# A change to a kernel

A Trainium2 kernel in raw Bass. Each change is traced through the code before it is run; then its result is given, and at the end why.

## The inputs

From the reference program:

~~~python
kernel_name = 'mk_sandwich_d1_jaxref_r4_83e46d'
_drawn_inputs = setup_inputs
def setup_inputs(seed: int=0):
    np.random.seed(seed)
    _w = jnp.asarray
    def _L0_attn_setup():
        import jax, jax.numpy as jnp
        import numpy as np
        D_MODEL = 256
        NUM_HEADS = 16
        HEAD_DIM = D_MODEL // NUM_HEADS
        key = jax.random.key(seed)
        ks = jax.random.split(key, 5)
        B, S = (1, 1024)
        scale = 0.02
        return {'x': jax.random.normal(ks[0], (B, S, D_MODEL), dtype=jnp.float32), 'w_q': jax.random.normal(ks[1], (D_MODEL, D_MODEL), dtype=jnp.float32) * scale, 'w_k': jax.random.normal(ks[2], (D_MODEL, D_MODEL), dtype=jnp.float32) * scale, 'w_v': jax.random.normal(ks[3], (D_MODEL, D_MODEL), dtype=jnp.float32) * scale, 'w_o': jax.random.normal(ks[4], (D_MODEL, D_MODEL), dtype=jnp.float32) * scale}
    _L0_attn_in = _L0_attn_setup()
    def _L0_ffn_setup():
        import jax, jax.numpy as jnp
        import numpy as np
        DIM = 256
        def _reference_tuple_inner(x, W_r, W_k, W_v, mu_r, mu_k):
            B, T, C = x.shape
            x_prev = jnp.concatenate([jnp.zeros((B, 1, C), x.dtype), x[:, :-1, :]], axis=1)
            xr = mu_r * x + (1.0 - mu_r) * x_prev
            xk = mu_k * x + (1.0 - mu_k) * x_prev
            r = jax.nn.sigmoid(jnp.einsum('btc,dc->btd', xr, W_r))
            k = jnp.einsum('btc,dc->btd', xk, W_k)
            k_act = jnp.square(jax.nn.relu(k))
            out = r * jnp.einsum('btc,dc->btd', k_act, W_v)
            new_state = x[:, -1, :]
            return (out, new_state)
        key = jax.random.key(seed)
        ks = jax.random.split(key, 6)
        B, T, C = (8, 512, DIM)
        x = jax.random.normal(ks[0], (B, T, C), dtype=jnp.float32)
        s = 1.0 / np.sqrt(C)
        W_r = jax.random.uniform(ks[1], (C, C), jnp.float32, -s, s)
        W_k = jax.random.uniform(ks[2], (C, C), jnp.float32, -s, s)
        W_v = jax.random.uniform(ks[3], (C, C), jnp.float32, -s, s)
        mu_r = jax.random.uniform(ks[4], (C,), jnp.float32)
        mu_k = jax.random.uniform(ks[5], (C,), jnp.float32)
        return {'x': x, 'W_r': W_r, 'W_k': W_k, 'W_v': W_v, 'mu_r': mu_r, 'mu_k': mu_k}
    _L0_ffn_in = _L0_ffn_setup()
    _d = {'L0_attn_x': _L0_attn_in['x'], 'L0_attn_w_q': _L0_attn_in['w_q'], 'L0_attn_w_k': _L0_attn_in['w_k'], 'L0_attn_w_v': _L0_attn_in['w_v'], 'L0_attn_w_o': _L0_attn_in['w_o'], 'L0_ffn_W_r': _L0_ffn_in['W_r'], 'L0_ffn_W_k': _L0_ffn_in['W_k'], 'L0_ffn_W_v': _L0_ffn_in['W_v'], 'L0_ffn_mu_r': _L0_ffn_in['mu_r'], 'L0_ffn_mu_k': _L0_ffn_in['mu_k']}
    _x0 = _d['L0_attn_x']
    _d['L0_attn_x'] = jax.random.normal(jax.random.fold_in(jax.random.key(seed), 1), (8, 1024, 256), dtype=_x0.dtype)
    del _x0
    return _d
def setup_inputs(seed=0):
    import zlib
    import numpy as np
    out = dict(_drawn_inputs(seed))
    spreads = {}
    factors = {}
    for name, (base, spread) in spreads.items():
        noise = np.random.default_rng([zlib.crc32(name.encode()), seed]).standard_normal(out[name].shape)
        drawn = base * np.exp(spread * noise) if base else spread * noise
        out[name] = jnp.asarray(drawn.astype(out[name].dtype))
    for name, factor in factors.items():
        out[name] = (out[name] * factor).astype(out[name].dtype)
    return out
~~~

## The kernel

This version passes the check below. Parts that the changes do not touch are left out, as marked.

~~~python
from contextlib import ExitStack
import collections
import itertools
import concourse.bass as bass
import numpy as np
from concourse import mybir
F32 = mybir.dt.float32
F32R = mybir.dt.float32r
BF16 = mybir.dt.bfloat16
I32 = mybir.dt.int32
ALU = mybir.AluOpType
ACT = mybir.ActivationFunctionType
AX = mybir.AxisListType
B, S, D, H = 8, 1024, 256, 16
# ... lines 15 to 19 left out
Q_RUNS = ((0, 0, 2), (2, 1, 1))
K_RUNS = ((0, 0, 1), (1, 0, 2))
ROWS, SHIFT = 50, 48
W_NAMES = ("wq", "wk", "wv", "wo", "wkf", "wvf", "wr")
class Engine:
    def __init__(self, sem):
        self.sem, self.n, self.queue = sem, 0, []
    def op(self, fn, *waits):
        self.n += 1
        self.queue.append((fn, waits, self.sem, 1))
        return (self.sem, self.n)
    def last(self):
        return (self.sem, self.n)
    def quiet(self, fn, *waits):
        self.queue.append((fn, waits, None, 0))
    def dma(self, fn, counter, *waits):
        counter[1] += 16
        self.queue.append((fn, waits, counter[0], 16))
        return (counter[0], counter[1])
def sandwich_kernel(nc, x, wpack, consts, out):
    with ExitStack() as ctx:
        def sb(name, shape, dt=F32):
            return ctx.enter_context(nc.sbuf_tensor(name, shape, dt))
        def sem(name):
            return ctx.enter_context(nc.semaphore(name))
# ... lines 45 to 50 left out
        half = sb("half", [128, 8])
        xA = sb("xA", [128, 8, 256])
# ... lines 53 to 55 left out
        Bf = [sb(f"B{i}", [128, 1024], F32R) for i in range(2)]
# ... lines 57 to 60 left out
        T = [sb(f"T{i}", [128, 512]) for i in range(2)]
# ... lines 62 to 65 left out
        QS = [sb(f"QS{i}", [128, 2, 1024], F32R) for i in range(4)]
        KS = [sb(f"KS{i}", [128, 2, 1024], F32R) for i in range(4)]
        PT = [sb(f"PT{i}", [128, 4, 512]) for i in range(2)]
        V = [sb(f"V{i}", [128, 8, 16, 17]) for i in range(2)]
        st = sb("st", [128, 8, 6])
        mv = sb("mv", [128, 8, 2])
# ... lines 72 to 83 left out
        PO = ctx.enter_context(nc.psum_tensor("O", [128, 512], F32))
        PM = [ctx.enter_context(nc.psum_tensor(f"M{i}", [128, 512], F32)) for i in range(3)]
        pe, act, dve, pool = (Engine(sem(f"s_{n}")) for n in ("pe", "act", "dve", "pool"))
        sp = Engine(None)
        s_const = [sem("s_const"), 0]
        s_w = [[sem(f"s_w{i}"), 0] for i in range(4)]
        s_xa = [[sem(f"s_xa{i}"), 0] for i in range(2)]
        s_xb = [[sem(f"s_xb{i}"), 0] for i in range(2)]
# ... lines 92 to 98 stand in the diff
        g_pe, g_dve, g_sp = sem("g_pe"), sem("g_dve"), sem("g_sp")
        state = {"xA_read": None, "qk_read": None, "ln1": {}}
        x_here = {}
        def load_xa(b):
            for g in range(2):
                x_here[b, g] = sp.dma(lambda e, g=g: e.dma_start(
                    xA[:, 4 * g:4 * g + 4, :], x[b, g * 512:g * 512 + 512, :].rearrange("(t p) c -> p t c", p=128)),
# ... lines 106 to 108 left out
        def load_weights(eng, dst, *names):
            n, k = W_NAMES.index(names[0]), len(names)
            tok = eng.dma(lambda e: e.dma_start(dst[:, 0:512 * k], wpack[:, 512 * n:512 * (n + k)]), s_w[n // 2])
            for m, name in enumerate(names):
                stage[name] = (dst[:, 512 * m:512 * m + 512], tok)
        load_xa(0)
        wide = CC[:, :, :, :].rearrange("p m y r -> p (m y r)")
        wide_here = act.dma(lambda e: e.dma_start(wide, wpack[:, 3588:4612]), s_wide)
        load_weights(act, A, "wq", "wk")
        sp.dma(lambda e: e.dma_start(ident[:, :], consts[:, 0:128]), s_const)
        sp.dma(lambda e: e.dma_start(mask[:, :], consts[:, 128:256]), s_const)
        c_here = sp.dma(lambda e: e.dma_start(mu[:, :], wpack[:, 3584:3588]), s_const)
        pool.op(lambda e: e.memset(ones[:, :], 1.0))
        half_set = pool.op(lambda e: e.memset(half[:, :], -0.5))
        lines = [pool.op(lambda e, i=i: e.memset(PT[i][0:2, :, :], 1.0 - i)) for i in range(2)]
# ... lines 124 to 133 stand in the diff
                tk["On_read"] = pe.op(lambda e: e.matmul(PS[1][:, 0, :], On[:, 0:128], On[:, :], start=True, stop=True),
                                      on_set)
        for i in range(2):
            v_ones = dve.op(lambda e, i=i: e.memset(V[i][:, :, :, 16:17], 1.0))
        tk = {"acc_free": dve.op(lambda e: e.memset(PO[:, :], 1.0))}
        bank_free, freed_at = [[], [], []], [-9, -9, -9]
        waiting = []
        tile, took, now = [[], []], [0.0, 0.0], [None, None]
        step_now = [-9]
        resting = []
        class Block:
            cost, banks = 2, 1
            def __init__(self, chain, half, ready, done, queued=(), tokens=None):
                self.chain, self.half, self.ready, self.done = chain, half, ready, done
                self.seen, self.queued, self.tokens = None, queued, tokens
        class Turn:
            cost, banks = 1, 1
            def __init__(self, chain, src, ready, done, tokens=None):
                self.chain, self.src, self.ready, self.done = chain, src, ready, done
                self.seen, self.queued, self.tokens = None, (), tokens
        def until_rest(work):
            for said in work or ():
                if said == REST:
                    resting.append(work)
                    return
        freed = itertools.count()
        freed_as = [-1, -1, -1]
        def free_bank(k, d):
            bank_free[k] = [d]
            freed_at[k], freed_as[k] = step_now[0], next(freed)
        def choose(age):
            behind = set()
            banks = [k for k in range(3) if bank_free[k] is not None and step_now[0] >= freed_at[k] + age]
            banks.sort(key=lambda k: freed_as[k])
            for block in waiting:
                if block.chain not in behind and block.seen is not None and step_now[0] >= block.seen + age \
                        and len(banks) >= block.banks and all(key in tk for key in block.queued):
                    if isinstance(block, Turn) and now[0] is not None and now[0].tokens == block.tokens is not None:
                        return None
                    waiting.remove(block)
                    block.bank = banks[:block.banks]
                    block.waits = [(*block.ready(), *bank_free[k]) for k in block.bank]
                    for k in block.bank:
                        bank_free[k] = None
                    return block
                behind.add(block.chain)
            return None
        def queue(ops, *waits):
            return [(cost, fn, waits if k == 0 else ()) for k, (cost, fn) in enumerate(ops)]
        def turn(block):
            k, = block.bank
            for t in range(4):
                fn = lambda e, t=t: e.transpose(PM[k][:, t * 128:t * 128 + 128], block.src(t), ident[:, :])
                if t < 3:
                    pe.quiet(fn, *(block.waits[0] if t == 0 else ()))
                else:
                    p = pe.op(fn)
            until_rest(block.done(k, PM[k], p))
        def begin(age, turns):
            took[:] = 0.0, 0.0
            block = choose(age)
# ... lines 195 to 198 left out
            if now[0] is not None:
                tile[0] = queue(now[0].half(PM[now[0].bank[0]], 0), *now[0].waits[0])
# ... lines 201 to 203 left out
        def emit(limit0, limit1, ends):
            while True:
# ... lines 206 to 209 left out
                cost, fn, waits = tile[a].pop(0)
                took[a] += cost
                if tile[a]:
                    pe.quiet(fn, *waits)
                else:
                    ends[a] = pe.op(fn, *waits)
        def step_part(age, turns):
# ... lines 217 to 224 left out
            if ends[1] is not None:
                block = now[1]
# ... lines 227 to 229 left out
        def pump(left, age=1, between=None):
            for block in waiting:
                if block.seen is None and block.ready() is not None:
                    block.seen = step_now[0]
            need = sum(block.cost for block in waiting) + bool(tile[0] or tile[1])
# ... lines 235 to 242 left out
        def run_all():
            while waiting or tile[0] or tile[1] or now[0] or resting:
                pump(0, 0)
                again, resting[:] = resting[:], []
                for work in again:
                    until_rest(work)
        def rows_of(a):
            return slice(64 * a, 64 * a + 64) if a < 2 else slice(0, 128)
        def feature_half(name, mt, moving):
            n = W_NAMES.index(name)
            def half(m, a):
                rows, out = rows_of(a), []
                for k, (c, (i, j)) in enumerate(itertools.product(range(2), TERMS)):
                    w = (WH, WL)[i][rows, n, c, mt * 128:mt * 128 + 128]
                    out.append((.216, lambda e, k=k, w=w, v=moving(j, c, rows): e.matmul(
                        m[:, :], w, v, start=(a != 1 and k == 0), stop=(a != 0 and k == 5))))
                return out
            return half
        def token_half(name, still):
            n = W_NAMES.index(name)
            def half(m, a):
                rows, out = rows_of(a), []
                for k, (t, c, (i, j)) in enumerate(itertools.product(range(2), range(2), TERMS)):
                    w = (WH, WL)[j][rows, n, c, :]
                    out.append((.117, lambda e, k=k, t=t, w=w, v=still(i, c, t, rows): e.matmul(
                        m[:, t * 256:t * 256 + 256], v, w, start=(a != 1 and k == 0),
                        stop=(a != 0 and k % 6 == 5), skip_group_check=True)))
                return out
            return half
# ... lines 272 to 278 left out
        copier = ["act"]
        def side():
            return dve if copier[0] == "act" else pool
        def copy(dst, src, *waits):
            if copier[0] == "act":
                return act.op(lambda e: e.activation(dst, src, ACT.Copy), *waits)
            return dve.op(lambda e: e.tensor_copy(dst, src), *waits)
        v_ready = {}
        v_read = {}
        here = {}
# ... lines 289 to 293 left out
        def ln1_stats(b, g):
            ts = range(4 * g, 4 * g + 4)
            toks = [dve.op(lambda e, t=t: e.bn_stats(st[:, t, :], xA[:, t, :]), x_here[b, g]) for t in ts]
            for t, k in zip(ts, toks):
                d = dve.op(lambda e, t=t: e.bn_aggr(mv[:, t, :], st[:, t, :]), k)
            cols = slice(4 * g, 4 * g + 4)
            p = pool.op(lambda e, cols=cols: e.tensor_scalar(ve[:, cols], mv[:, cols, 1], EPS, None, ALU.add),
# ... lines 301 to 309 stand in the diff
            def ready():
                return (state["ln1"][b, g], c_here) if (b, g) in state["ln1"] else None
            def done(k, m, p):
                cols = slice(g * 512, g * 512 + 512)
                state["xA_read"] = p
                d = copy(xnT[0][:, c, cols], m[:, :], p, state["qk_read"])
                d = dve.op(lambda e: e.tensor_tensor(xnT[1][:, c, cols], m[:, :], xnT[0][:, c, cols].bitcast(F32),
                                                     ALU.subtract), d)
                free_bank(k, d)
                xnt_ready[b, c, g] = d
            return Turn("ahead", lambda t: xA[:, 4 * g + t, c * 128:c * 128 + 128], ready, done, g)
# ... lines 321 to 325 left out
        def p_qk(b, i, mt, n):
            cols = slice(n * 512, n * 512 + 512)
            def done(k, m, p):
                state["qk_read"] = p
                u = i if b else next(sent) % 3
                hi, lo = parts[u]
                h = copy(hi.bitcast(F32R), m[:, :], p, *part_read[u])
                d = dve.op(lambda e: e.tensor_tensor(lo.bitcast(F32R), m[:, :], hi, ALU.subtract), h)
                free_bank(k, d)
                for j in range(2):
                    dst = scr[i, 8 * mt:8 * mt + 8, i ^ j ^ 1, :, cols]
                    tok = sp.dma(lambda e, j=j, dst=dst: e.dma_start(dst, parts[u][j]), s_scr[u],
                                 (h, d)[j], *scr_read.get(mt, []))
                part_read[u] = [tok]
                stored[b, mt, i, n] = tok
            return Block("ahead", feature_half(("wq", "wk")[i], mt, lambda j, c, rows: xnT[j][rows, c, cols]),
                         xnt_of(b, n, "wk"), done, tokens=n)
        def p_v(b, g):
            def still(i, c, t, rows):
                return xnT[i][rows, c, (2 * g + t) * 128:(2 * g + t) * 128 + 128]
            def done(k, m, p):
                d = copy(
                    V[b % 2][:, 2 * g:2 * g + 2, :, 0:16],
# ... lines 349 to 356 stand in the diff
            cols, dst = slice(n * 512, n * 512 + 512), (QS, KS)[i][0]
            def done(k, m, tok):
# ... lines 359 to 376 stand in the diff
                    still = Bf[j][rows, 512 * i + 256 * c + 128 * p:512 * i + 256 * c + 128 * p + 128]
                    out.append((.216, lambda e, k=k, still=still, v=xnT[l][rows, c, cols]: e.matmul(
# ... lines 379 to 385 stand in the diff
            for i in tensors:
                dst, runs = ((QS, Q_RUNS), (KS, K_RUNS))[i]
                waits = [stored[b, qd // 2, i, n] for n in halves] + [quad_done.get((b - 1, qd)), rows_all]
                for a, (slot, j, n) in itertools.product(range(2), runs):
                    tok = sp.dma(lambda e, i=i, dst=dst, a=a, slot=slot, j=j, n=n: e.dma_start(
                        dst[qd][64 * a + 16 * slot:64 * a + 16 * (slot + n), :, cols].bitcast(F32),
                        scr[i, 4 * qd + a:4 * qd + 4:2, j:j + n, :, cols].rearrange("h j r n -> (j r) h n")),
                        counter, *waits)
            for i, n in itertools.product(tensors, halves):
                here[b, qd, i, n] = [tok]
            scr_read[qd // 2] = (scr_read.get(qd // 2, []) + [tok])[-2:]
# ... lines 397 to 399 left out
        last_exp = {}
        def maxima(b, qd, hf):
            n = gen[0]
            gen[0] += 1
# ... lines 404 to 410 stand in the diff
                    rows = slice(64 * a, 64 * a + SHIFT)
                    if u >= 2:
                        e.wait_ge(g_dve, 19 * n + u - 1)
                    for kh in range(2):
                        ins = e.matmul(PS[u % 2][:, kh, :], QS[qd][rows, p, qt * 128:qt * 128 + 128],
                                       KS[qd][rows, p, kh * 512:kh * 512 + 512], start=True, stop=True)
# ... lines 417 to 421 left out
            rows = C16
            tmp = R16
            def on_dve(e):
# ... lines 425 to 433 left out
                e.wait_ge(g_dve, 19 * n + 17)
                e.tensor_copy(rows[:, 0, :].bitcast(F32R), tmp[:, 0, :]).then_inc(g_dve, 1)
                e.wait_ge(g_dve, 19 * n + 18)
                e.tensor_tensor(rows[:, 1, :].bitcast(F32R), tmp[:, 0, :], rows[:, 0, :], ALU.subtract)\
# ... lines 438 to 444 stand in the diff
                                .rearrange("a (q n) -> a q n", n=128), rows[row:row + 4, t, :]).then_inc(g_sp, 16)
            pe.queue.append((on_pe, "if", None, 0))
            dve.queue.append((on_dve, "if", None, 0))
            sp.queue.append((on_sp, "if", None, 0))
        exp_of, pv_of, s_of = {}, {}, {}
        steps = [(b, qd, hf, kt) for b in range(B) for hf in range(2) for qd in range(4) for kt in range(8)]
        def scores(i, *pairs):
            b, qd, hf, kt = steps[i]
# ... lines 453 to 459 stand in the diff
                    rows = slice(64 * a, 64 * a + ROWS)
                    fn = lambda e, p=p, a=a, rows=rows: e.matmul(
                        PS[p][:, a, :], KS[qd][rows, p, kt * 128:kt * 128 + 128],
                        QS[qd][rows, p, hf * 512:hf * 512 + 512], start=True, stop=True)
                    if a == 0:
                        pe.quiet(fn, *waits)
                    else:
                        s_of[i, p] = pe.op(fn)
                e_fn = lambda e, p=p: e.activation(PT[i % 2][:, 2 * p:2 * p + 2, :], PS[p][:, :, :], ACT.Exp,
# ... lines 469 to 471 left out
        def values(i):
            b, qd, hf, kt = steps[i]
            g = i // 8
            waits = [exp_of[i, 0], exp_of[i, 1], v_ready[b, kt // 2]]
            if kt == 0:
                waits.append(tk["acc_free"])
            for j in range(4):
                fn = lambda e, j=j: e.matmul(PO[32 * j:32 * j + 17, :], V[b % 2][:, kt, 4 * qd + j, :],
                                             PT[i % 2][:, j, :], start=(kt == 0), stop=(kt == 7))
                if j < 3:
                    pe.quiet(fn, *waits)
                    waits = []
                else:
                    pv_of[i] = pe.op(fn)
            v_read[b] = pv_of[i]
            quad_done[b, qd] = pv_of[i]
            if kt == 7:
                until_rest(quad(g, qd))
                if i == len(steps) - 1:
                    resting.insert(0, resting.pop())
        def quad(g, qd):
            if g == len(steps) // 8 - 1:
                yield from last_quad(g, qd)
                return
            at, half = T[g % 2], qd % 2
            view = at[:, :].rearrange("p (y r) -> p y r", r=32)
            d = act.op(lambda e: e.activation(On[:, :], PO[:, :], ACT.Copy), pv_of[8 * g + 7], tk.get("On_read"))
# ... lines 499 to 504 left out
            d = dve.op(lambda e: e.tensor_tensor(CC[:, qd // 2, :, 16 * half:16 * half + 16], view[:, :, 0:16], over,
                                                 ALU.mult), d, tk.get("CC_read"))
            tk["rec_read"] = tk["T", g % 2] = d
            if not half:
                return
            yield REST
            cols = slice(512 * (qd // 2), 512 * (qd // 2) + 512)
            d = dve.op(lambda e: e.transpose(at[:, :], CC[:, qd // 2, :, :].rearrange("p y r -> p (y r)")), d)
# ... lines 513 to 517 left out
        def last_quad(g, qd):
            at, half, parts_of = T[g % 2], qd % 2, [{}, {}]
# ... lines 520 to 551 left out
        def load_xb(u):
            b, hf = u // 2, u % 2
# ... lines 554 to 570 left out
        def normed(n, dst, src, *waits):
            return dve.op(lambda e: e.tensor_scalar(dst, src, mvh[:, n, 0:1], rsh[:, n:n + 1],
                                                    ALU.subtract, ALU.mult), *waits)
        def o_y(u, g):
            hf = u % 2
            def done(k, m, p):
# ... lines 577 to 605 left out
        def o_z(u, c):
            def done(k, m, p):
                d = copy(Z[:, c, 1:513], m[:, :], p, tk.get("Z_read"), *(part_read[2] if u == 0 else ()))
                free_bank(k, d)
                if u % 2 == 0:
                    d0 = dve.op(lambda e: e.memset(Z[:, c, 0:1], 0.0), tk.get("Z_read"))
                else:
                    d0 = dve.op(lambda e: e.tensor_copy(Z[:, c, 0:1], carry[:, c:c + 1]), tk["carry", c])
                tk["z", c] = [d, d0]
                if u == 2 * B - 1:
                    if c:
                        tk["A_read"] = p
                    last_mix(u, c)
                    return
                tk["carry", c] = dve.op(lambda e: e.tensor_copy(carry[:, c:c + 1], Z[:, c, 512:513]), d, d0)
                if c:
                    tk["A_read"] = p
                    yield from mix(u)
# ... lines 624 to 656 left out
        def last_mix(u, c):
            def mixed(c, out, col, *waits):
                diff = lent_last[c][1]
                return dve.op(lambda e: e.scalar_tensor_tensor(
                    out=out, in0=diff[:, :], scalar=mu[:, col + c:col + c + 1], in1=Z[:, c, 0:512],
                    op0=ALU.mult, op1=ALU.add), *waits)
# ... lines 663 to 682 left out
        def o_k(u, mt):
            def done(k, m, p):
                k1, r, f1 = borrow()
                if u == 2 * B - 1:
                    d = act.op(lambda e: e.activation(r[:, :], m[:, :], ACT.Relu), p, *f1)
                    free_bank(k, d)
                    tk["sq", mt] = k1, r, dve.op(lambda e: e.tensor_tensor(r[:, :], r[:, :], r[:, :], ALU.mult), d)
                    if mt:
                        for t in range(2):
                            k1, r, q = tk["sq", t]
                            tk["hi", t] = copy(C[0][:, t * 512:t * 512 + 512], r[:, :], q, p)
                        yield REST
                        for t in range(2):
                            k1, r, q = tk["sq", t]
                            cols = slice(t * 512, t * 512 + 512)
                            tk["kact", u, t] = dve.op(lambda e, r=r, cols=cols: e.tensor_tensor(
                                C[1][:, cols], r[:, :], C[0][:, cols].bitcast(F32), ALU.subtract), tk["hi", t])
                            scratch_free[k1] = [tk["kact", u, t]]
                    return
                d = dve.op(lambda e: e.tensor_scalar(r[:, :], m[:, :], 0.0, None, ALU.max), p, *f1)
                free_bank(k, d)
                tk["sq", mt] = k1, r, side().op(lambda e: e.tensor_tensor(r[:, :], r[:, :], r[:, :], ALU.mult), d)
                if not mt:
                    return
                yield REST
                for t in range(2):
                    part(t, p)
# ... lines 710 to 717 left out
            return Block("behind", feature_half("wkf", mt, lambda j, c, rows: C[j][rows, c * 512:c * 512 + 512]),
                         have(("xk", u, 0), ("xk", u, 1), more=("wkf",)), done, (("xr", u, 0),) * mt)
        def sig_of(u, g):
            if u == 2 * B - 1:
                return PT[0][:, g, :]
            return Z[:, :, :].rearrange("p a b -> p (a b)")[:, g * 512:g * 512 + 512]
        def o_r(u, g):
            def done(k, m, p):
                tk["B_read"] = p
                sg = sig_of(u, g)
                z_free = [tk["mixed", 0], tk["mixed", 1], tk["carry", 0], tk["carry", 1]]
                if u == 2 * B - 1:
                    z_free = [pv_of[len(steps) - 1]]
                if u == 2 * B - 1:
                    for n in (2 * g, 2 * g + 1):
                        tk["xB", g] = dve.op(lambda e, n=n: e.tensor_scalar(
                            xB[u % 2][:, n, :], xB[u % 2][:, n, :], gsm[:, n:n + 1], None, ALU.subtract),
                            tk["xn2", u, g], tk["off", g])
                d = act.op(lambda e: e.activation(sg, m[:, :], ACT.Tanh, scale=0.5), p, *z_free)
                free_bank(k, d)
                tk["sig", u, g] = d
            def still(i, c, t, rows):
                return Bf[i][rows, c * 512 + (2 * g + t) * 128:c * 512 + (2 * g + t) * 128 + 128]
            return Block("behind", token_half("wr", still), have(("xr", u, 0), ("xr", u, 1), more=("wr",)), done)
        def o_v(u, g):
            b, hf = u // 2, u % 2
            def done(k, m, p):
# ... lines 745 to 757 left out
                q = side().op(lambda e: e.tensor_tensor(xB[hf][:, ts, :], xB[hf][:, ts, :], At[:, ts, :], ALU.add),
                              d, tk.get(("xB", g)))
                tk["A_free"] = q
                if u == 2 * B - 1:
                    out_done[hf] = sp.dma(lambda e: e.dma_start(
                        out[b, hf * 512 + g * 256:hf * 512 + g * 256 + 256, :].rearrange("(t p) c -> p t c", p=128),
                        xB[hf][:, ts, :]), s_out[hf], q)
                elif g == 1:
                    out_done[hf] = sp.dma(lambda e: e.dma_start(
                        out[b, hf * 512:hf * 512 + 512, :].rearrange("(t p) c -> p t c", p=128),
                        xB[hf][:, :, :]), s_out[hf], tk["added", hf], q)
                tk["added", hf] = q
            def still(i, c, t, rows):
# ... lines 771 to 782 stand in the diff
            if word[0] == "W":
                if b == 1:
                    return
                b, word = b - 1, "V"
            if word[0] in "TQKVDE":
                if b == B:
                    return
                waiting.append(p_turn(b, *at) if word[0] == "T" else p_v(b, *at) if word[0] == "V" else
                               p_direct("DE".index(word[0]), *at) if word[0] in "DE" else
                               p_qk(b, "QK".index(word[0]), *at))
                if waiting[-1].ready() is not None:
                    waiting[-1].seen = step_now[0] - 1
            elif u >= 0:
                waiting.append({"y": o_y, "z": o_z, "k": o_k, "r": o_r, "v": o_v}[word[0]](u, *at))
        def split_weights(names):
            for name in names:
                n = W_NAMES.index(name)
                src, here = stage[name]
                hi = WH[:, n, :, :].rearrange("p a b -> p (a b)")
                lo = WL[:, n, :, :].rearrange("p a b -> p (a b)")
                if name == "wvf":
                    d = dve.op(lambda e, src=src: e.tensor_scalar(src, src, 0.5, None, ALU.mult), here)
                    d = copy(hi, src, d)
                else:
# ... lines 807 to 816 stand in the diff
        for n, m in ((0, m0), (1, m1)):
            for t in range(2):
                for k in range(2):
                    wt = stage[("wq", "wk")[n]][0][:, k * 256 + t * 128:k * 256 + t * 128 + 128]
                    fn = lambda e, m=m, t=t, k=k, wt=wt: e.matmul(m[:, t * 128:t * 128 + 128], wt, wt,
                                                                  start=(k == 0), stop=(k == 1))
# ... lines 823 to 837 stand in the diff
            d = dve.op(lambda e, t=t: e.tensor_tensor(gram[:, t * 128:t * 128 + 128],
                                                      m0[:, t * 128:t * 128 + 128], mask[:, :], ALU.mult),
                       grams, c_here, *fs)
        d = dve.op(lambda e: e.tensor_tensor(temp[:, 256:512], m1, gram, ALU.mult), d)
        gram_set = dve.op(lambda e: e.tensor_reduce(gsm[:, 0:2], temp[:, 256:512].rearrange("p (t n) -> p t n", t=2),
# ... lines 843 to 845 left out
        def sum_heads():
            p = pe.op(lambda e: e.matmul(m0[:, 0:2], mask[:, :], gsm[:, 0:2], start=True, stop=True), *flagging)
            lim = (RANGE / (SCALE * D)) ** 2
            flagging[:] = [dve.op(lambda e: e.tensor_scalar(gsm[:, 2:4], m0[:, 0:2], lim, None, ALU.is_lt), p)]
        def sum_all():
            p = pe.op(lambda e: e.matmul(m1[0:1, 0:2], ones[:, :], gsm[:, 2:4], start=True, stop=True),
                      *flagging, half_set)
# ... lines 853 to 880 stand in the diff
                go = 2
                for work in rested[:go]:
                    until_rest(work)
                resting[:0] = rested[go:]
                if u == 0 and 7 <= s < 11:
                    split_weights([("wr", "wo", "wkf", "wvf")[s - 7]])
# ... lines 887 to 894 stand in the diff
                    k = LN1_AT.index(s)
                    (ln1_stats, ln1_norm)[k % 2](b + 2, k // 2)
                if b + 1 < B and hf == 1 and s in SPREAD_AT:
                    spread(b + 1, SPREAD_AT.index(s))
            if b + 1 < B and hf == 1:
                spread(b + 1, 3)
        copier[0] = "act"
        run_all()
        def rest_no_more():
            while resting:
                again, resting[:] = resting[:], []
                for work in again:
                    until_rest(work)
        idle = xA[:, 0:2, :].rearrange("p t c -> p (t c)")
        for word in "3 y0 y1 8 z0 z1 5 k0 k1 r0 r1 v0 v1".split():
            if word.isdigit():
                for k in range(int(word)):
                    pe.quiet(lambda e: e.matmul(PS[1][:, 0, :], ident[:, :], idle, start=True, stop=True),
                             *exp_of.values(), state["ln1"][B - 1, 0])
# ... lines 914 to 933 stand in the diff
            reg = None
            waited = {}
            for fn, waits, sm, by in eng.queue:
                if isinstance(waits, str):
                    if reg is None:
                        e.wait_ge(flagged[0], flagged[1])
                        reg = e.value_load(flag[0:1, 0:1], min_val=0, max_val=1)
                    with e.If(reg):
                        fn(e)
                    continue
                need = {}
                for wt in waits:
# ... lines 946 to 953 left out
                ins = fn(e)
# ... lines 955 to 957 left out
        def _(e):
            play(e, sp)
            for c in s_scr:
                e.wait_ge(c[0], c[1])
            for hf in range(2):
                e.wait_ge(s_out[hf][0], s_out[hf][1])
        @program.gpsimd
        def _(e):
            play(e, pool)
        @program.scalar
        def _(e):
            play(e, act)
        @program.vector
        def _(e):
            play(e, dve)
        @program.tensor
        def _(e):
            play(e, pe)
def kernel(**inputs):
# ... lines 977 to 980 left out
    def rows(a, order=_np.arange(256)):
# ... lines 982 to 986 left out
    packed = [rows(inputs[n], turned) if n == "L0_attn_w_o" else rows(inputs[n]) for n in names]
# ... lines 988 to 1001 left out
~~~

## The check

Each version is built for the chip and then run in the instruction-level simulator with its race detector on. The run must end, and the outputs must be finite and agree with the reference within bounds. A version can fail by a data race, a semaphore race, a deadlock, NaN or inf, wrong values, a read of memory that it has not written, or a refusal by the build. The simulator fills memory that was never written with NaN and refuses most reads of bytes that still belong to an earlier tile. The race detector takes semaphore waits and drains, with what follows from them, as order. Queue order serves between TensorE's matmuls and transposes, except in the row-tile case below; on another engine it does not order a compute instruction's write after an earlier compute instruction's read, whatever the distance. It also counts as data races, when nothing orders them, two engines on one PSUM bank and 32-partition quadrant, reads included; two matmuls from different row tiles of one tiling mode into one bank and quadrant; and two Pool instructions in which different Q7 cores both read or both write the same 16 partitions, the cores being counted from each operand's start partition. A wait on an engine's compute instruction covers its earlier compute instructions. Most reads of SBUF or PSUM bytes last written under another tensor's name are refused, padding included.

## Change 1, to the kernel above

~~~diff
--- before.py
+++ after.py
@@ -92,7 +92,7 @@
         s_out = [[sem(f"s_out{i}"), 0] for i in range(2)]
         s_qk = [[sem(f"s_qk{i}"), 0] for i in range(4)]
         s_first = [[sem(f"s_first{i}"), 0] for i in range(10)]
-        s_rows, s_wide = [sem("s_rows"), 0], [sem("s_wide"), 0]
+        s_rows, s_rows0, s_wide = [sem("s_rows"), 0], [sem("s_rows0"), 0], [sem("s_wide"), 0]
         s_scr = [[sem(f"s_scr{i}"), 0] for i in range(3)]
         scr = nc.dram_tensor("scr", [2, 16, 2, 16, 1024], F32, kind="Internal").ap()
         stored, scr_read = {}, {}
@@ -124,10 +124,13 @@
         load_weights(sp, xb_flat[0], "wv", "wo")
         load_weights(sp, xb_flat[1], "wkf", "wvf")
         load_weights(sp, T[0], "wr")
+        rows_of_quad = [None, None]
         for qd, i, a in itertools.product(range(4), range(2), range(2)):
-            rows_all = sp.dma(lambda e, a=a, i=i, dst=(KS, QS)[i][qd]: e.dma_start(
+            tok = sp.dma(lambda e, a=a, i=i, dst=(KS, QS)[i][qd]: e.dma_start(
                 dst[64 * a + SHIFT:64 * a + SHIFT + 2, :, :].bitcast(F32).rearrange("s p n -> s (p n)"),
-                PT[i][0:2, :, :].rearrange("s j n -> s (j n)")), s_rows, *lines)
+                PT[i][0:2, :, :].rearrange("s j n -> s (j n)")), s_rows if qd else s_rows0, *lines)
+            rows_of_quad[min(qd, 1)] = tok
+        rows_all = rows_of_quad[1]
         on_set = dve.op(lambda e: e.memset(On[:, :], 1.0))
         def keep_warm(n):
             for i in range(n):
@@ -301,9 +304,9 @@
                         d)
             ln1_r[g] = pool.op(lambda e, cols=cols: e.tensor_tensor(rs1[:, cols], ve[:, cols], half[:, cols],
                                                                     ALU.pow), p, half_set)
-        def ln1_norm(b, g):
+        def ln1_norm(b, g, eng=dve):
             for t in range(4 * g, 4 * g + 4):
-                d = dve.op(lambda e, t=t: e.tensor_scalar(xA[:, t, :], xA[:, t, :], mv[:, t, 0:1],
+                d = eng.op(lambda e, t=t: e.tensor_scalar(xA[:, t, :], xA[:, t, :], mv[:, t, 0:1],
                                                           rs1[:, t:t + 1], ALU.subtract, ALU.mult), ln1_r[g])
             state["ln1"][b, g] = d
         def p_turn(b, g, c):
@@ -349,8 +352,6 @@
                     m[:, :].rearrange("p (t h r) -> p t h r", t=2, h=16), p, v_read.get(b - 2), v_ones)
                 free_bank(k, d)
                 v_ready[b, g] = d
-                if meanwhile:
-                    meanwhile.pop(0)()
                 state["qk_read"] = p
             return Block("ahead", token_half("wv", still), xnt_of(b, g // 2, "wv"), done, tokens=g // 2)
         def p_direct(i, p, n):
@@ -359,18 +360,13 @@
                 state["qk_read"] = tk["B_read"] = tok
                 for a in range(2):
                     rows = slice(64 * a, 64 * a + SHIFT)
-                    if n:
-                        h = dve.op(lambda e, rows=rows: e.tensor_copy(dst[rows, p, cols], m[rows, :]), tok)
-                    else:
-                        h = act.op(lambda e, rows=rows: e.activation(dst[rows, p, cols], m[rows, :], ACT.Copy), tok)
+                    h = act.op(lambda e, rows=rows: e.activation(dst[rows, p, cols], m[rows, :], ACT.Copy), tok)
                 for a in range(2):
                     rows = slice(64 * a + 32 * i, 64 * a + 32 * i + 16)
                     d = dve.op(lambda e, rows=rows: e.tensor_tensor(dst[rows, p, cols], m[rows, :],
                                                                     dst[rows, p, cols].bitcast(F32), ALU.subtract), h)
                 free_bank(k, d)
                 here.setdefault((0, 0, i, n), []).append(d)
-                if meanwhile:
-                    meanwhile.pop(0)()
             def half(m, a):
                 rows, out = rows_of(a), []
                 for k, (c, (j, l)) in enumerate(itertools.product(range(2), TERMS)):
@@ -379,7 +375,6 @@
                         m[:, :], still, v, start=(a != 1 and k == 0), stop=(a != 0 and k == 5))))
                 return out
             return Block("ahead", half, xnt_of(0, n, "wide"), done, tokens=n)
-        meanwhile = []
         def spread(b, qd, tensors=(0, 1), halves=(0, 1), counter=None):
             counter = counter or s_qk[qd]
             cols = slice(512 * halves[0], 512 * halves[-1] + 512)
@@ -404,7 +399,7 @@
             exps = list(last_exp.values())
             all_here = here[b, qd, 0, hf] + here[b, qd, 1, 0] + here[b, qd, 1, 1]
             def on_pe(e):
-                for w_ in exps + all_here + [rows_all]:
+                for w_ in exps + all_here + rows_of_quad:
                     e.wait_ge(w_[0], w_[1])
                 for u in range(16):
                     a, p, qt = u // 8, u // 4 % 2, 4 * hf + u % 4
@@ -438,7 +433,8 @@
                     .then_inc(g_dve, 1)
             def on_sp(e):
                 e.wait_ge(g_dve, 19 * n + 19)
-                e.wait_ge(rows_all[0], rows_all[1])
+                for w_ in rows_of_quad:
+                    e.wait_ge(w_[0], w_[1])
                 for a, p, t in itertools.product(range(2), range(2), range(2)):
                     at, row = 64 * a + SHIFT + t, 8 * a + 4 * p
                     e.dma_start(QS[qd][at:at + 1, p, 512 * hf:512 * hf + 512].bitcast(F32)
@@ -453,7 +449,10 @@
             if kt == 0 and 0 in pairs:
                 maxima(b, qd, hf)
             for p in pairs:
-                waits = [rows_all, *here[b, qd, 0, hf], *here[b, qd, 1, kt // 4]]
+                if b == qd == hf == 0:
+                    waits = [*rows_of_quad, flagged, here[0, 0, 0, hf][p], here[0, 0, 1, kt // 4][p]]
+                else:
+                    waits = [*rows_of_quad, *here[b, qd, 0, hf], *here[b, qd, 1, kt // 4]]
                 if (i - 1, p) in exp_of:
                     waits.append(exp_of[i - 1, p])
                 for a in range(2):
@@ -771,12 +770,13 @@
                 return C[i][rows, c * 512 + (2 * g + t) * 128:c * 512 + (2 * g + t) * 128 + 128]
             return Block("behind", token_half("wvf", still), have(("kact", u, 0), ("kact", u, 1), more=("wvf",)), done,
                          (("sig", u, g),))
-        FIRST = "Q00 K00 V2 K01 V3 Q10 K10 K11 Q01 Q11"
+        ALONE = ("V1 Q00", "K00")
+        FIRST = "V2 K01 V3 Q10 K10 K11 Q01 Q11"
         EVEN = "W3 T00 T01 y0 y1 Q00 K00 T10 T11 z0 z1 k0 k1 r0 r1 v0 v1 Q01 K01"
         ODD = "y0 y1 z0 z1 k0 k1 r0 r1 v0 v1 Q10 K10 Q11 K11 V0 V1 V2"
         LN1_AT = (2, 6, 13, 16)
         SPREAD_AT = (12, 18, 26)
-        FIRST_SPREADS = {3: [(1, (0, 1), (0,))], 6: [(1, (1,), (1,))], 7: [(2, (0, 1), (0,))], 8: [(2, (1,), (1,))],
+        FIRST_SPREADS = {2: [(1, (0, 1), (0,))], 6: [(1, (1,), (1,))], 7: [(2, (0, 1), (0,))], 8: [(2, (1,), (1,))],
                          10: [(3, (0, 1), (0,)), (3, (1,), (1,))], 16: [(qd, (0,), (1,)) for qd in range(4)]}
         def block(b, u, word):
             at = [int(d) for d in word[1:]]
@@ -807,10 +807,23 @@
                     d = copy(hi, src, here)
                 split_of[name] = dve.op(lambda e, lo=lo, src=src, hi=hi: e.tensor_tensor(lo, src, hi.bitcast(F32),
                                                                                       ALU.subtract), d)
-        def run(words):
-            for word in words.split():
-                block(0, 0, word)
-            run_all()
+        def alone(b, u, word, then=None):
+            block(b, u, word)
+            waiting[-1].seen = step_now[0]
+            piece = choose(0)
+            if isinstance(piece, Turn):
+                turn(piece)
+                return
+            m = PM[piece.bank[0]]
+            ops = piece.half(m, 2)
+            for k, (_, fn) in enumerate(ops):
+                if k + 1 < len(ops):
+                    pe.quiet(fn, *(piece.waits[0] if k == 0 else ()))
+                else:
+                    p = pe.op(fn)
+            if then:
+                then()
+            until_rest(piece.done(piece.bank[0], m, p))
         split_of = {}
         m0, m1 = PS[0][:, 0, 0:256], PS[0][:, 1, 0:256]
         keep_warm(3)
@@ -823,15 +836,17 @@
                     grams = pe.op(fn, stage["wq"][1])
         keep_warm(2)
         ln1_stats(0, 0)
+        ln1_stats(0, 1)
         ln1_norm(0, 0)
+        ln1_norm(0, 1, pool)
         for i in range(2):
             cols = slice(512 * i, 512 * i + 512)
             d = copy(Bf[0][:, cols], wide[:, cols], wide_here)
             split_of["wide"] = tk["CC_read"] = dve.op(lambda e, cols=cols: e.tensor_tensor(
                 Bf[1][:, cols], wide[:, cols], Bf[0][:, cols].bitcast(F32), ALU.subtract), d)
-        run("T00 T01")
-        keep_warm(2)
-        ln1_stats(0, 1)
+        for word in ("T00", "T01"):
+            alone(0, 0, word)
+        keep_warm(1)
         ks, temp, fs = borrow()
         gram = temp[:, 0:256]
         for t in range(2):
@@ -853,28 +868,40 @@
             d = dve.op(lambda e: e.tensor_reduce(gsm[0:1, 4:5], m1[0:1, 0:2], AX.X, ALU.add), p)
             flagging[:] = [dve.op(lambda e: e.tensor_scalar(flag[0:1, 0:1], gsm[0:1, 4:5], 255.5, None, ALU.is_lt),
                                   d)]
-        meanwhile[:] = [lambda: ln1_norm(0, 1), lambda: (split_weights(["wv"]), sum_heads(), keep_warm(1)),
-                       lambda: (keep_warm(2), sum_all()), lambda: None, lambda: split_weights(["wq", "wk"])]
-        run("D00 E00 D10 E10 T10 T11 V0 V1 E01 E11")
+        alone(0, 0, "D00")
+        alone(0, 0, "E00", sum_heads)
+        alone(0, 0, "T10")
+        alone(0, 0, "D10", sum_all)
+        alone(0, 0, "T11")
+        split_weights(["wv"])
+        alone(0, 0, "E10")
         flagged, = flagging
+        alone(0, 0, "E01")
+        alone(0, 0, "E11")
         load_xa(1)
         scores(0, 0, 1)
-        copier[0] = "dve"
+        alone(0, 0, "V0")
+        split_weights(["wq", "wk"])
         for u in range(2 * B):
             b, hf = u // 2, u % 2
-            if u == 0:
-                for word in FIRST.split():
-                    block(0, -1, word)
-            for word in (EVEN, ODD)[hf].split():
-                block(b + 1, u - 1, word)
             for s in range(32):
                 i = step_now[0] = 32 * u + s
+                if (u, s) == (0, len(ALONE)):
+                    copier[0] = "dve"
+                    for word in FIRST.split():
+                        block(0, -1, word)
+                if s == (0 if u else len(ALONE)):
+                    for word in (EVEN, ODD)[hf].split():
+                        block(b + 1, u - 1, word)
                 nxt = i + 1 < len(steps)
                 if nxt:
                     scores(i + 1, 0)
                 if s == 12:
                     load_xb(u)
                 rested, resting[:] = resting[:], []
+                if u == 0 and s < len(ALONE):
+                    for word in ALONE[s].split():
+                        alone(0, -1, word)
                 age = 2 if b + 1 == B and s < (5 if hf else 20) else 1
                 pump(0 if u == 0 and s < 9 else 32 - s, age, (lambda: scores(i + 1, 1)) if nxt else None)
                 values(i)
@@ -887,8 +914,8 @@
                 if u == 0:
                     for work in FIRST_SPREADS.get(s, ()):
                         spread(0, *work, s_first.pop())
-                if u == 0 and s in (2, 3, 4, 5):
-                    (ln1_stats, ln1_norm)[s % 2](1, s // 2 - 1)
+                if u == 0 and s in (4, 5, 6, 7):
+                    (ln1_stats, ln1_norm)[s % 2](1, s // 2 - 2)
                 if b + 2 < B and (hf, s) == (0, 20):
                     load_xa(b + 2)
                 if hf == 1 and s in LN1_AT and b + 2 < B:
@@ -914,20 +941,7 @@
                 continue
             if word not in ("y1", "v1"):
                 rest_no_more()
-            block(B, 2 * B - 1, word)
-            waiting[-1].seen = step_now[0]
-            piece = choose(0)
-            if isinstance(piece, Turn):
-                turn(piece)
-                continue
-            m = PM[piece.bank[0]]
-            ops = piece.half(m, 2)
-            for k, (_, fn) in enumerate(ops):
-                if k + 1 < len(ops):
-                    pe.quiet(fn, *(piece.waits[0] if k == 0 else ()))
-                else:
-                    p = pe.op(fn)
-            until_rest(piece.done(piece.bank[0], m, p))
+            alone(B, 2 * B - 1, word)
         rest_no_more()
         program = ctx.enter_context(nc.Block())
         def play(e, eng):
~~~

### Trace

1. Hunks in order.
- A semaphore `s_rows0` is added.
- The row DMAs for `qd == 0` go to `s_rows0` (4 DMAs) and the other 12 to `s_rows`. `rows_of_quad` holds both tokens, and `rows_all` is now the second.
- `ln1_norm` takes an engine.
- The `meanwhile` hooks go from `p_v` and `p_direct`, and all direct copies move to ScalarE.
- `maxima` (PE and SP sides) and `scores` wait on both row tokens. For `b == qd == hf == 0`, `scores` waits on `flagged` and on `here[...][p]` only.
- Word lists and `FIRST_SPREADS` shift. `alone` replaces `run`.
- The prologue is reordered, and V1, Q00 and K00 run inside steps 0 and 1.
- Word blocks are queued after `step_now` is set.
- `ln1` for batch 1 moves to steps 4 to 7. The tail uses `alone`.

2. Row semaphores. The loop gives `s_rows0` 4·16 = 64 and `s_rows` 12·16 = 192, and each token is overwritten until it holds its full total, so no partial count is awaited. Who still waits on `rows_all` alone? Only `spread`, also for qd 0. Its runs write partitions 64a+0 to 64a+47 (`Q_RUNS` slots 0..1 and 2, `K_RUNS` slots 0 and 1..2), while the row DMAs write 64a+48 and 64a+49, so those are disjoint. The DMAs also read `PT[i][0:2]`, which the first exponentials overwrite. Those follow `s_of`, and each score carries `*rows_of_quad`, so the DMA reads are ordered before the PT writes. `on_sp` writes row 48 or 49 after waiting on both tokens.

3. Pool normalisation. `ln1_norm(0, 1, pool)` reads `mv` (DVE), `rs1` (Pool) and `xA` (DMA and bn_stats). Its wait `ln1_r[1]` is a Pool completion. That op waited `p`, and `p` waited the last bn_aggr on DVE, which waited bn_stats and so `x_here`. Every producer, and the earlier DVE reads of xA tiles 4..7, precede it. All operands are SBUF, start at partition 0, and are fp32 with [128,1] scalars, so PSUM is not touched and each Q7 core stays on its own partitions.

Who reads next? T10 and T11 wait `state["ln1"][0, 1]`, now a Pool token. Who overwrites `mv`, `rs1` and `xA`? `load_xa(1)` is issued after T11; its wait lines are left out, but `state["xA_read"]` is set by the `done` of each `p_turn`. A PE completion after T11 covers the Pool op, and batch 1's bn_aggr and Pool statistics follow that DMA.

4. Can `alone` pick a piece? At the prologue `step_now` is -9 and `freed_at` is -9, so with age 0 all three banks qualify. `seen` is set to the current step. `waiting` holds one block, and `now[0]` is not busy at these points. T00/T01 need ln1(0,0); T10/T11 need ln1(0,1). D and E need "wide"; V0 comes after `split_weights(["wv"])`; Q00 at s = 0 after `split_weights(["wq", "wk"])`. A full-array half (`rows_of(2)`) has start at k == 0 and stop at k == 5, or k % 6 == 5 for token halves, so groups are well formed. `bank_free` tokens gate each reuse of a bank.

5. Scores with reduced waits. `here` lists fill in call order: D00 then D10 for [0,0,0,0], E00 then E10 for [0,0,1,0], E01 then E11 for [0,0,1,1]. Index p therefore names the piece that wrote plane p. The token is the last DVE subtract, which waited the last ScalarE copy, so both 48-row groups are complete. For hf = 1 the `else` branch is used, so the one-element list from `spread` at s = 16 is not indexed by p.

6. PSUM bank of the flag computation. `m0` and `m1` lie in PS[0], which score (0, p=0) overwrites. Is DVE finished? `flagged` is the last op of `sum_all`, after the DVE reads of m0 and m1. `scores(0, 0, 1)` is called after `flagged, = flagging`, and the list has been replaced by `sum_all` after D10. PS[1] was written by `keep_warm`; the last one precedes D00 on PE, and the p=1 score waits on the D10 token, which is past it in completion as well as in issue order. A row-tile hazard there is therefore covered.

7. `sum_heads` inside E00. `then()` queues its matmul before `done`, waits on `flagging` (its initial assignment is left out), and DVE reads m0 after `p`. `sum_all` waits that DVE token plus `half_set`, the Pool op after the `ones` memset.

8. Direct copies on ScalarE. ACT reads the bank twice, then DVE reads it with wait `h`, the later of the two ACT ops. ACT and DVE never overlap on that bank, and `free_bank(k, d)` follows the last DVE read. Output partitions start at 0 or 64.

9. Missing keys. `values(0)` needs V0, done in the prologue; `values(2)` needs V1, done at s = 0. `spread` at s = 2 needs `stored[0,0,0,0]` and `stored[0,0,1,0]`: Q00 at s = 0, K00 at s = 1. From s = 2 the list V2 K01 V3 Q10 K10 K11 occupies the same places it held when two blocks stood before it from s = 0. V2 (needed at s = 4), K01 (spread at 6), V3 (needed at 6), Q10/K10 (7) and K11 (8) keep their margin. The pacing lines of `pump` are left out, as is whether `between` runs with empty `waiting` at s = 0 and 1. `scores(i + 1, 1)` depends on that; the printed lines do not show a failure.

10. `seen` shift. For u ≥ 1 blocks now get seen = 32u-1 rather than 32u-2. With age 1 they still start at 32u. With age 2 (u = 14, word W3 giving V3 of batch 7) the start slips to s = 1, and V3 is used at s = 6. Several steps remain for one block.

11. Batch 1 `ln1` at s = 4..7: `s // 2 - 2` gives 0, 0, 1, 1, statistics at even s and norm at odd s. T00 stands behind eight FIRST blocks, so it finds its state or waits for `seen`.

12. Deadlock. Every queued wait names a token already issued earlier in program order. The conditional bodies wait first on `flagged`, whose PE, DVE and Pool producers stand earlier on their queues. V0 and the wq/wk splits now follow the first conditional body, and nothing inside that body needs them. The ScalarE copies of V0 and V1 behind exponentials wait on PE ops issued before them.

13. Copier. It stays "act" through step 1 and becomes "dve" at s = 2, before the first `side()` user. Q00 and K00 copies on ACT carry `part_read`, and the DVE remainder waits on `h`.

14. Weighing: no fault closed as real. The riskiest new access is score (0, p=0) overwriting PS[0] with fewer waits, closed by `flagged` in its wait list. The remaining risk is in the left-out pacing of `pump`. The forecast is a pass.

Verdict before the run: it passes the check (chance of passing: 82 in 100).

### Result

The version passed the check. It also gave the right result on a Trainium2 chip.

## Why change 1 passed

A near version failed with a data race:

~~~text
RaceCondition: Single-core race (core 0)
WRITE(PT0) without proper synchronization with prior op READ(PT0) that updates s_rows to 160, but this WRITE only waited on s_rows >= 0. The prior op is SDMA packets on HWDGE queue of SP (qSPDynamicHW) engines 0,1 (#21 on engine 0).
Prior Instruction I-74 :  SP DMACopy out=[dt.float32@KS3_set+229376:[[2048, 2], [1, 2048]]] in=[dt.float32@PT0_set:[[2048, 2], [1, 2048]]] queue=qSPDynamicHW mode=Copy oob_is_err=True cce_op=AluOpType.bypass single_packet=False ant_dge_precooked=False  update:S[s_rows]+=16
[cut]
~~~

From that version to this one:

~~~diff
--- before.py
+++ after.py
@@ -451,5 +451,5 @@
             for p in pairs:
                 if b == qd == hf == 0:
-                    waits = [rows_of_quad[0], flagged, here[0, 0, 0, hf][p], here[0, 0, 1, kt // 4][p]]
+                    waits = [*rows_of_quad, flagged, here[0, 0, 0, hf][p], here[0, 0, 1, kt // 4][p]]
                 else:
                     waits = [*rows_of_quad, *here[b, qd, 0, hf], *here[b, qd, 1, kt // 4]]
~~~

The easiest thing to lose was the read of `PT` by the row DMAs. In the prologue each of those DMAs copies `PT[i][0:2, :, :]` into rows 48 and 49 of a quad's `KS` or `QS`. The exponential of step 0 then overwrites `PT[0]`.

This change splits the count: four DMAs of quad 0 add 64 to `s_rows0`, and the other twelve add 192 to `s_rows`. Scores of quad 0 need only the first group as operands, but the exponentials of steps 0 and 1 behind them overwrite `PT[0]` and `PT[1]`, which eight DMAs each read, so together they need all sixteen reads finished. `*rows_of_quad` in the first branch of `scores` waits for both totals, and the exponential follows those scores.

The near version had `rows_of_quad[0]` there. Its message names I-74, the quad 3 `KS` copy out of `PT0` that raises `s_rows` to 160 (the tenth of twelve), and a write of `PT0` that waited on `s_rows >= 0`. The wait in `maxima` gave no cover, since it stands under `e.If(reg)`. Before the change, `rows_all` in every score gave the order.

The deciding rule, from the DMA skill page, is that a DMA's full semaphore increment shows it done; the increments of DMAs issued before it do not. A wait on `s_rows0` therefore says nothing about the DMAs that count on `s_rows`, and the message reports that the write had no wait on `s_rows`.

The trace in hindsight. The forecast was right. Step 2 decided it: it names the `PT[i][0:2]` reads, the exponentials that overwrite them, and `*rows_of_quad` as the order; its 64 and 192 recount. Step 14 ranks the `PS[0]` overwrite as riskiest, while the near run broke on step 2's place.

Step 8 is false in "Output partitions start at 0 or 64": that holds for the ScalarE copies, but the DVE subtract uses `64 * a + 32 * i`, so for i = 1 it starts at 32 and 96. Nothing fails by it.

Steps 3, 7 and 9 leaned on left-out lines: the wait of `load_xa`, the first value of `flagging`, and the pacing of `pump`. The pass settles these doubts for this version, and the chip run gave the right result.

To carry over. When a DMA group's semaphore is split so that early consumers wait on less, check the DMAs' source buffer as well as their destination: whatever overwrites the source must still be ordered after every DMA of the group that reads those bytes, also when a conditional body is skipped.
